# A change to a kernel

A Trainium2 kernel in Tile. Each change is traced through the code before it is run; then its result is given, and at the end why.

## The inputs

From the reference program:

~~~python
kernel_name = 'mk_adaln_ffn_d1_seqx_r4_7f282e'
_drawn_inputs = setup_inputs
def setup_inputs(seed: int=0):
    np.random.seed(seed)
    _w = jnp.asarray
    def _rec_inputs():
        import jax
        import jax.numpy as jnp
        _rk = jax.random.key(seed)
        x = -7.109e-05 + 0.9999 * jax.random.normal(jax.random.fold_in(_rk, 1), (32, 64, 1024), jnp.float32)
        _lenS = 64 - jax.random.randint(jax.random.fold_in(_rk, 7), (32,), 0, max(1, 64 // 4) + 1, jnp.int32)
        _lenS2 = 64 - jax.random.randint(jax.random.fold_in(_rk, 8), (32,), 0, max(1, 64 // 4) + 1, jnp.int32)
        itok_B_0_15 = jax.random.randint(jax.random.fold_in(_rk, 11), (32,), 0, 16, jnp.int32)
        return (x, itok_B_0_15)
    x, itok_B_0_15 = _rec_inputs()
    def _L0_cond_setup():
        import jax, jax.numpy as jnp
        import numpy as np
        B, C, T = (64, 64, 1024)
        S, D = (16, 64)
        key = jax.random.key(seed)
        k1, k2, k3 = jax.random.split(key, 3)
        x = jax.random.normal(k1, (B, C, T), dtype=jnp.float32)
        condition = jax.random.randint(k2, (B,), 0, S, dtype=jnp.int64)
        bound = float(np.sqrt(6.0 / C))
        weights = jax.random.uniform(k3, (S, C, D), dtype=jnp.float32, minval=-bound, maxval=bound)
        return {'x': x, 'condition': condition, 'weights': weights}
    _L0_cond_all = _L0_cond_setup()
    _L0_cond_in = {k: v for k, v in _L0_cond_all.items() if k in ('weights',)}
    del _L0_cond_all
    def _L0_ffn_setup():
        import jax, jax.numpy as jnp
        import numpy as np
        B, S, D, F = (4, 512, 1024, 4096)
        key = jax.random.key(seed)
        k = jax.random.split(key, 5)
        scale_in = 1.0 / np.sqrt(D)
        scale_out = 1.0 / np.sqrt(F)
        return {'input': jax.random.normal(k[0], (B, S, D), dtype=jnp.float32), 'inter_w': jax.random.normal(k[1], (D, F), dtype=jnp.float32) * scale_in, 'inter_b': jax.random.normal(k[2], (F,), dtype=jnp.float32) * 0.02, 'output_w': jax.random.normal(k[3], (F, D), dtype=jnp.float32) * scale_out, 'output_b': jax.random.normal(k[4], (D,), dtype=jnp.float32) * 0.02}
    _L0_ffn_all = _L0_ffn_setup()
    _L0_ffn_in = {k: v for k, v in _L0_ffn_all.items() if k in ('inter_w', 'inter_b', 'output_w', 'output_b')}
    del _L0_ffn_all
    return {'x': x, 'itok_B_0_15': itok_B_0_15, 'L0_cond_weights': _L0_cond_in['weights'], 'L0_ffn_inter_w': _L0_ffn_in['inter_w'], 'L0_ffn_inter_b': _L0_ffn_in['inter_b'], 'L0_ffn_output_w': _L0_ffn_in['output_w'], 'L0_ffn_output_b': _L0_ffn_in['output_b']}
def setup_inputs(seed=0):
    import zlib
    import numpy as np
    out = dict(_drawn_inputs(seed))
    spreads = {}
    factors = {'L0_ffn_inter_b': 5.585, 'L0_ffn_output_b': 3.976}
    for name, (base, spread) in spreads.items():
        noise = np.random.default_rng([zlib.crc32(name.encode()), seed]).standard_normal(out[name].shape)
        drawn = base * np.exp(spread * noise) if base else spread * noise
        out[name] = jnp.asarray(drawn.astype(out[name].dtype))
    for name, factor in factors.items():
        out[name] = (out[name] * factor).astype(out[name].dtype)
    return out
~~~

## The kernel

This version passes the check below.

~~~python
from contextlib import ExitStack
import concourse.bass as bass
import concourse.tile as tile
from concourse import mybir
from concourse.bass import ts
from concourse._compat import with_exitstack
F32 = mybir.dt.float32
I32 = mybir.dt.int32
AF = mybir.ActivationFunctionType
ALU = mybir.AluOpType
PSUM = bass.MemoryType.PSUM
DRAM = bass.MemoryType.DRAM
LEFT = {1: "11", 2: "12", 3: "s4", 4: "22", 5: "s1", 6: "s2", 7: "s3"}
RIGHT = {1: "11", 2: "21", 3: "22", 4: "t4", 5: "t1", 6: "t2", 7: "t3"}
OUTER = (1, 2, 6, 7, 4, 5, 3)
INNER = (
    (0, 1, "A", True, (0, 0)),
    (1, 2, "B", True, (0, 0)),
    (2, 5, "C", True, (1, 1)),
    (3, 6, "A", False, (0, 1)),
    (5, 3, "C", False, (0, 1)),
    (6, 7, "A", False, (1, 1)),
    (11, 4, "A", False, (1, 0)),
)
SUBS = ((0, 0), (0, 1), (1, 0), (1, 1))
STATE = {
    1: ((("X", None),), None),
    2: ((("D", "X"),), ("D", (0, 0))),
    6: ((("X", "X"),), None),
    7: ((("V", "X"),), None),
    4: ((("D", "V"),), ("D", (1, 0))),
    5: ((("V", "V"), ("X", "X")), ("V", (1, 1))),
    3: ((("X", "X"),), ("X", (0, 1))),
}
@with_exitstack
def kernel_body(
    ctx: ExitStack,
    tc: tile.TileContext,
    x: bass.AP,
    cond: bass.AP,
    cond_w: bass.AP,
    inter_w: bass.AP,
    inter_b: bass.AP,
    output_w: bass.AP,
    output_b: bass.AP,
    out: bass.AP,
):
    nc = tc.nc
    P = 128
    B, C, T = x.shape
    S, _, D = cond_w.shape
    F = inter_w.shape[1]
    assert 2 * C == P and 2 * D == P
    NR = B // 2
    NH = 2
    HR = NR // NH
    NK = T // P
    KQ = NK // 2
    W = 256
    NG = F // (8 * P)
    MAXP = 1024
    dram = ctx.enter_context(tc.tile_pool(name="dram", bufs=1, space=DRAM))
    YD = {"11": 0, "21": 1, "12": 2, "22": 3, "t1": 2, "t2": 4, "t3": 5, "t4": 6}
    y1_d = [dram.tile([P, KQ, 2 * W], F32, name=f"y1_d{n}") for n in range(7)]
    y1_t1 = dram.tile([P, KQ, 2 * W], F32, name="y1_t1")
    hs_d = [
        dram.tile([7, 2, 2, P, NG, 2, W], F32, name=f"hs_d{a}") for a in range(NH)
    ]
    w2t_d = dram.tile([4, 2, 2, P, NG, 2, W], F32, name="w2t_d")
    HS = {"11": 0, "12": 1, "22": 2, "s1": 3, "s2": 4, "s3": 5, "s4": 6}
    WT = {"t1": 0, "t2": 1, "t3": 2, "t4": 3}
    x_rows = x.rearrange("(i j) c t -> i (j c) t", j=2)
    out_rows = out.rearrange("(i j) c t -> i (j c) t", j=2)
    w1_v = inter_w.rearrange("(k p) f -> p k f", p=P)
    w2_v = output_w.rearrange("(s A a u p) n -> a A s u p n", A=2, a=2, u=2, p=P)
    table = cond_w.rearrange("s c d -> (s c) d")
    const = ctx.enter_context(tc.tile_pool(name="const", bufs=1))
    cond_sb = const.tile([P, B], I32, name="cond_sb")
    row_c = const.tile([P, NR], I32, name="row_c")
    rows = const.tile([P, NR], I32, name="rows")
    b1 = const.tile([P, F // P], F32, name="b1")
    wpool = ctx.enter_context(tc.tile_pool(name="w", bufs=6))
    cpool = ctx.enter_context(tc.tile_pool(name="c", bufs=14))
    left1 = ctx.enter_context(ExitStack())
    misc = left1.enter_context(tc.tile_pool(name="misc", bufs=2))
    w1i = left1.enter_context(tc.tile_pool(name="w1i", bufs=8))
    yq = ctx.enter_context(tc.tile_pool(name="yq", bufs=7, side="right"))
    right1 = ctx.enter_context(ExitStack())
    yia = right1.enter_context(tc.tile_pool(name="yia", bufs=3, side="right"))
    x0 = right1.enter_context(ExitStack())
    xpool = x0.enter_context(tc.tile_pool(name="x0", bufs=6, side="right"))
    wsel = x0.enter_context(tc.tile_pool(name="wsel", bufs=1, side="right")).tile(
        [P, NR, D], F32, name="wsel"
    )
    pst = ctx.enter_context(tc.tile_pool(name="pst", bufs=2, space=PSUM))
    psx_ctx = ctx.enter_context(ExitStack())
    psx = psx_ctx.enter_context(tc.tile_pool(name="psx", bufs=3, space=PSUM))
    late = {}
    steps = []
    def at(time, fn, *args):
        steps.append((time, len(steps), fn, args))
    def run():
        for _, _, fn, args in sorted(steps, key=lambda e: e[:2]):
            fn(*args)
        steps.clear()
    def add(eng, o, a, b, sub=False):
        eng.tensor_tensor(o, a, b, ALU.subtract if sub else ALU.add)
    def cut(t):
        n = t.shape[1]
        step = min(n, max(1, MAXP // t.shape[2]))
        return [slice(i, i + step) for i in range(0, n, step)]
    def pool_add(o, a, b, sub=False):
        for c in cut(o):
            add(nc.gpsimd, o[:, c, :], a[:, c, :], b[:, c, :], sub)
    uid = [0]
    def to_psum(src):
        uid[0] += 1
        t = pst.tile([P, 2, W], F32, tag="t", name=f"t{uid[0]}")
        t = t.rearrange("p k n -> p (k n)") if len(src.shape) == 2 else t
        nc.scalar.copy(t, src)
        return t
    def right_sums(time, get, gap=0.5):
        e = {}
        v = nc.vector
        def one():
            e.update(get())
            e["p"] = to_psum(e["12"])
        def two():
            add(v, e["t3"], e["22"], e["p"], sub=True)
        def three():
            add(v, e["t1"], e["p"], e["11"], sub=True)
            e["p"] = to_psum(e["11"])
        def four():
            add(v, e["t2"], e["p"], e["t3"])
            e["p"] = to_psum(e["21"])
        def five():
            add(v, e["t4"], e["p"], e["t2"], sub=True)
        for j, f in enumerate((one, two, three, four, five)):
            at(time + j * gap, f)
    def blk(q, a, b):
        return q[:, 2 * a : 2 * a + 2, ts(b, W)]
    def lblk(q, a, b):
        return blk(q, b, a)
    def start_rows():
        nc.sync.dma_start(cond_sb, cond[None, :].to_broadcast([P, B]))
        cond_v = cond_sb.rearrange("p (i j) -> p j i", j=2)
        for j in range(2):
            half = slice(j * C, (j + 1) * C)
            nc.gpsimd.iota(row_c[half, :], [[0, NR]], channel_multiplier=1)
        for j in range(2):
            half = slice(j * C, (j + 1) * C)
            nc.vector.scalar_tensor_tensor(
                rows[half, :], cond_v[half, j, :], float(C), row_c[half, :],
                op0=ALU.mult, op1=ALU.add,
            )
    def gather(i):
        nc.gpsimd.indirect_dma_start(
            out=wsel[:, i, :],
            out_offset=None,
            in_=table,
            in_offset=bass.IndirectOffsetOnAxis(ap=rows[:, i : i + 1], axis=0),
        )
    XT = {}
    def load_x(i):
        XT[i] = xpool.tile([P, T], F32, tag="x0", name=f"x0_{i}")
        nc.sync.dma_start(XT[i], x_rows[i])
    Y = {}
    Y_ORDER = ("11", "21", "t2", "t3", "t4", "12", "22")
    def new_y(a, n):
        Y[a, n] = yq.tile([P, KQ, 2 * W], F32, tag="yq", name=f"y{n}_{a}")
        if n == "12":
            Y[a, "t1"] = Y[a, n]
    YS = {}
    PY = {}
    def mix(i):
        py = psx.tile([P, 2, NK, D], F32, tag="py", name=f"py{i}")
        for k in range(NK):
            for j in range(2):
                half = slice(j * C, (j + 1) * C)
                nc.tensor.matmul(
                    py[:, j, k, :],
                    XT[i][half, ts(k, P)],
                    wsel[half, i, :],
                    start=True,
                    stop=True,
                )
        PY[i] = py
    def mixed(i):
        a, r = divmod(i, HR)
        Bo, c = divmod(r, HR // 2)
        if a == 0:
            dests = [Y[0, f"{ko + 1}{Bo + 1}"][:, :, ts(c, P)] for ko in range(2)]
        else:
            if c % 2 == 0:
                YS[i // 2] = misc.tile([P, NK, 2 * P], F32, tag="m8", name=f"ys{i}")
            dests = [YS[i // 2][:, ts(ko, KQ), ts(c % 2, P)] for ko in range(2)]
        for ko in range(2):
            o = dests[ko].rearrange("p k (j d) -> p k j d", j=2)
            v = PY[i][:, :, ts(ko, KQ), :].rearrange("p j k d -> p k j d")
            if ko == 0:
                nc.scalar.copy(o, v)
            else:
                nc.vector.tensor_copy(o, v)
    def store_y1(i):
        r = i - HR
        Bo, c = divmod(r, HR // 2)
        for ko in range(2):
            nc.sync.dma_start(
                y1_d[YD[f"{ko + 1}{Bo + 1}"]][:, :, ts(c // 2, 2 * P)],
                YS[i // 2][:, ts(ko, KQ), :],
            )
    def end_mix():
        x0.close()
        psx_ctx.close()
        late["yib"] = right1.enter_context(
            tc.tile_pool(name="yib", bufs=3, side="right", reuse_waits="tile")
        )
        late["acc"] = ctx.enter_context(
            tc.tile_pool(name="psacc", bufs=2, space=PSUM, reuse_waits="tile")
        )
    def outer_y0(k):
        return lambda: {n: Y[0, n][:, k, :] for n in ("11", "12", "21", "22", "t1", "t2", "t3", "t4")}
    def load_piece(k, e):
        raw = misc.tile([P, 4, 2 * W], F32, tag="m8", name=f"yr{k}")
        for j, n in enumerate(("11", "12", "21", "22")):
            nc.sync.dma_start(raw[:, j, :], y1_d[YD[n]][:, k, :])
            e[n] = raw[:, j, :]
    def piece_targets(k, e):
        t = misc.tile([P, 4, 2 * W], F32, tag="m8", name=f"yt{k}")
        e["t1"] = e["12"]
        for j, n in enumerate(("t2", "t3", "t4")):
            e[n] = t[:, j, :]
        return e
    def store_piece(k, e):
        for n in ("t1", "t2", "t3", "t4"):
            d = y1_t1 if n == "t1" else y1_d[YD[n]]
            nc.sync.dma_start(d[:, k, :], e[n])
    def load_y1(n):
        new_y(1, n)
        d = y1_t1 if n == "12" else y1_d[YD[n]]
        nc.sync.dma_start(Y[1, n], d)
    YI = {}
    def inner_y(a, p):
        q = Y[a, RIGHT[p]]
        pool = yia if p in (1, 2) else late["yib"]
        t = lambda n: pool.tile([P, 2, W], F32, tag=f"yi{p}", name=f"y{n}_{a}_{p}")
        YI[a, p] = {
            "11": blk(q, 0, 0),
            "21": blk(q, 1, 0),
            "22": blk(q, 1, 1),
            "12": blk(q, 0, 1),
            "t1": blk(q, 0, 1),
            "t2": t("i2"),
            "t3": t("i3"),
            "t4": t("i4"),
        }
        return YI[a, p]
    W1 = {}
    def load_w1(it, n):
        s = it % NG
        a, b = int(n[0]) - 1, int(n[1]) - 1
        t = wpool.tile([P, KQ, 4 * P], F32, tag="w", name=f"w{n}_{it}")
        nc.sync.dma_start(t, w1_v[:, ts(b, KQ), ts(2 * s + a, 4 * P)])
        W1[it, n] = t
    def outer_w1(it, n):
        l11, l12, l21, l22 = (W1[it, m] for m in ("11", "12", "21", "22"))
        if n in ("s3", "s2"):
            W1[it, n] = wpool.tile([P, KQ, 4 * P], F32, tag="w", name=f"w{n}_{it}")
        if n == "s3":
            pool_add(W1[it, n], l11, l21, sub=True)
        elif n == "s1":
            pool_add(l21, l21, l22)
            W1[it, n] = l21
        elif n == "s2":
            pool_add(W1[it, n], l21, l11, sub=True)
        else:
            pool_add(l12, l12, W1[it, "s2"], sub=True)
            W1[it, n] = l12
    WI = {}
    def inner_w1(it, p):
        q = W1[it, LEFT[p]]
        t = lambda n: w1i.tile([P, 2, W], F32, tag="w1i", name=f"w{n}_{it}_{p}")
        s1 = t("i1") if p in (1, 2, 6) else lblk(q, 1, 0)
        s3, s2, s4 = t("i3"), t("i2"), t("i4")
        if p in (1, 2, 6):
            pool_add(s1, lblk(q, 1, 0), lblk(q, 1, 1))
            pool_add(s2, s1, lblk(q, 0, 0), sub=True)
            pool_add(s4, lblk(q, 0, 1), s2, sub=True)
            pool_add(s3, lblk(q, 0, 0), lblk(q, 1, 0), sub=True)
        else:
            pool_add(s3, lblk(q, 0, 0), lblk(q, 1, 0), sub=True)
            pool_add(s1, lblk(q, 1, 0), lblk(q, 1, 1))
            pool_add(s2, s1, lblk(q, 0, 0), sub=True)
            pool_add(s4, lblk(q, 0, 1), s2, sub=True)
        WI[it, p] = {
            "11": lblk(q, 0, 0),
            "12": lblk(q, 0, 1),
            "22": lblk(q, 1, 1),
            "s1": s1,
            "s2": s2,
            "s3": s3,
            "s4": s4,
        }
    state = {}
    accs = {}
    touched = set()
    def product(blkno, q, nm, mm, operands):
        _, p, bank, start, _ = q
        if start:
            accs[blkno, bank] = late["acc"].tile(
                [P, 2, W], F32, tag=bank, name=f"{nm}{bank}{blkno}"
            )
        mm(accs[blkno, bank], *operands(LEFT[p], RIGHT[p]), start)
    def read(blkno, key, q, nm):
        _, p, bank, _, sub = q
        acc = accs[blkno, bank]
        for tgt, src in STATE[key[1]][0]:
            first = (blkno, tgt, sub) not in touched
            touched.add((blkno, tgt, sub))
            if first and src != tgt:
                t = cpool.tile([P, 2, W], F32, tag="c", name=f"{nm}{tgt}{blkno}_{sub[0]}{sub[1]}")
                if src is None:
                    nc.scalar.copy(t, acc)
                else:
                    add(nc.vector, t, acc, state[src, sub])
                state[tgt, sub] = t
            else:
                t = state[tgt, sub]
                add(nc.vector, t, acc, t)
    def plan_block(base, unit, blkno, key, nm, mm, operands):
        last = {}
        for q in INNER:
            at(base + q[0] * unit, product, blkno, q, nm, mm, operands)
            at(base + (q[0] + 1) * unit, read, blkno, key, q, nm)
            last[q[4]] = base + (q[0] + 1) * unit
        return last
    def mm1(acc, lt, rt, start):
        for u in range(2):
            for k in range(2):
                nc.tensor.matmul(
                    acc[:, u, :],
                    lt[:, k, ts(u, P)],
                    rt[:, k, :],
                    start=start and u == 0 and k == 0,
                    stop=k == 1,
                    skip_group_check=True,
                )
    def mm2(acc, lt, rt, start):
        n = lt.shape[1]
        for v in range(2):
            for k in range(n):
                nc.tensor.matmul(
                    acc[:, v, :],
                    lt[:, k, ts(v, P)],
                    rt[:, k, :],
                    start=start and v == 0 and k == 0,
                    stop=k == n - 1,
                    skip_group_check=True,
                )
    H = {}
    def gelu(it, fin, sub):
        s = it % NG
        t = state[fin[0], sub]
        H[it, fin, sub] = t
        for u in range(2):
            f = 8 * s + 4 * fin[1][0] + 2 * sub[0] + u
            nc.scalar.activation(
                t[:, u, :], t[:, u, :], AF.Gelu_apprx_tanh, bias=b1[:, f : f + 1]
            )
    def store_h(it, fin, n):
        a, s = divmod(it, NG)
        A, Bo = fin[1]
        nc.sync.dma_start(hs_d[a][HS[n], A, Bo, :, s, :, :], H[it, fin, n])
    def hidden(base, it, fin):
        v = nc.vector
        subs = {"11": (0, 0), "12": (1, 0), "21": (0, 1), "22": (1, 1)}
        e = {}
        def get(n):
            H[it, fin, n] = e[n] = H[it, fin, subs[n]]
        def new(n):
            H[it, fin, n] = e[n] = cpool.tile(
                [P, 2, W], F32, tag="c", name=f"h{n}_{it}_{fin[1][0]}{fin[1][1]}"
            )
        def do_gelu(n):
            gelu(it, fin, subs[n])
            get(n)
        def a1():
            e["p"] = to_psum(e["21"])
        def a2():
            new("s3")
            add(v, e["s3"], e["11"], e["p"], sub=True)
        def a3():
            add(v, e["21"], e["p"], e["22"])
            H[it, fin, "s1"] = e["s1"] = e["21"]
            e["p"] = to_psum(e["11"])
        def a4():
            new("s2")
            add(v, e["s2"], e["s1"], e["p"], sub=True)
        def a5():
            e["p"] = to_psum(e["12"])
            new("s4")
        def a6():
            add(v, e["s4"], e["p"], e["s2"], sub=True)
        for n, t in (("11", 2.9), ("21", 6.9), ("22", 7.9), ("12", 12.9)):
            at(base + t, do_gelu, n)
        at(base + 8.3, a1)
        at(base + 9.3, a2)
        at(base + 9.6, a3)
        at(base + 10.6, a4)
        at(base + 13.4, a5)
        at(base + 14.4, a6)
        for n, t in (
            ("11", 4.2), ("22", 9.2), ("s3", 10.5), ("s1", 11), ("s2", 12), ("12", 14.2), ("s4", 15.6),
        ):
            at(base + t, store_h, it, fin, n)
    def load_w2(piece, e):
        s, A, u = piece
        t = misc.tile([P, 2, 2, 2 * W], F32, tag="m8", name=f"w2p_{s}{A}{u}")
        for a in range(2):
            nc.sync.dma_start(
                t[:, a, :, :], w2_v[a, A, s, u].rearrange("p (b n) -> p b n", b=2)
            )
            for b in range(2):
                e[f"{a + 1}{b + 1}"] = t[:, a, b, :]
        e["t1"], e["t2"], e["t3"], e["t4"] = e["12"], e["11"], e["22"], e["21"]
    def store_w2(piece, e):
        s, A, u = piece
        for n, j in WT.items():
            nc.sync.dma_start(
                w2t_d[j, A, :, :, s, u, :].rearrange("q p n -> p q n"),
                e[n].rearrange("p (q n) -> p q n", q=2),
            )
    at(-60, start_rows)
    for i in range(NR):
        at(-50 + 0.1 * i, gather, i)
    for n in Y_ORDER:
        at(-45, new_y, 0, n)
    MIX = 1.4
    t0 = -NR * MIX - 1
    for i in range(NR):
        at(-40 + 0.1 * i if i < 6 else t0 + (i - 6) * MIX + 1.5, load_x, i)
        at(t0 + i * MIX, mix, i)
        at(t0 + i * MIX + 1.6, mixed, i)
        if i >= HR and i % 2 == 1:
            at(t0 + i * MIX + 3, store_y1, i - 1)
    at(-39, load_w1, 0, "11")
    at(-38, load_w1, 0, "12")
    at(t0 + 7 * MIX, load_w1, 0, "21")
    at(t0 + 8.6 * MIX, load_w1, 0, "22")
    at(-1, lambda: nc.sync.dma_start(b1, inter_b.rearrange("(f p) -> p f", p=P)))
    at(t0 + 15.01 * MIX + 1.6, end_mix)
    ty = t0 + 8 * MIX + 1.8
    for k in range(KQ):
        right_sums(ty + 2.2 * k, outer_y0(k))
    right_sums(ty + 2.2 * KQ, lambda: inner_y(0, 1))
    right_sums(ty + 2.2 * KQ + 2.4, lambda: inner_y(0, 2))
    tz = ty + 2.2 * KQ + 5
    for j, p in enumerate((6, 7, 4, 5, 3)):
        right_sums(max(tz, 1.5) + 7 * j, lambda p=p: inner_y(0, p))
    nit = NH * NG
    W_AT = {
        1: -5, "s3": -1.5, "s1": 1.2, 2: 4, "s2": 7, 6: 10, 7: 13, "s4": 18.2,
        4: 21, 5: 24, 3: 27,
    }
    W_LOAD = {"11": 13, "12": 27, "21": 34, "22": 41}
    w2_pieces = [(s, A, u) for s in range(NG) for A in range(2) for u in range(2)]
    for it in range(nit):
        a, s = divmod(it, NG)
        b0 = 49 * it
        if it > 0:
            for n, t in W_LOAD.items():
                at(b0 - 49 + t, load_w1, it, n)
        for n, t in W_AT.items():
            if it == 0:
                t = {1: -12, 2: -9, "s3": -7, "s1": -5}.get(n, t)
            if isinstance(n, str):
                at(b0 + t, outer_w1, it, n)
            else:
                at(b0 + t, inner_w1, it, n)
        for o, p in enumerate(OUTER):
            b = b0 + 7 * o
            plan_block(
                b, 1, 7 * it + o, (it, p), "f", mm1,
                lambda l, r, it=it, p=p, a=a: (WI[it, p][l], YI[a, p][r]),
            )
            fin = STATE[p][1]
            if fin is not None:
                hidden(b, it, fin)
            if it == NG:
                at(b - 49 + 13, load_y1, Y_ORDER[o])
                right_sums(b - 49 + 20, lambda p=p: inner_y(1, p), gap=0.8)
        pieces = []
        if it == 1:
            for k in range(KQ):
                e = {}
                t = b0 + 4 + 11 * k
                at(t, load_piece, k, e)
                right_sums(t + 5, lambda k=k, e=e: piece_targets(k, e), gap=0.8)
                at(t + 10.5, store_piece, k, e)
        elif it >= 2:
            n = -(-len(w2_pieces) // (nit - 2))
            for j in range(n):
                i = (it - 2) * n + j
                if i < len(w2_pieces):
                    e = {}
                    t = b0 + 8 + 8 * j
                    at(t - 6, load_w2, w2_pieces[i], e)
                    right_sums(t, lambda e=e: e, gap=0.8)
                    at(t + 5, store_w2, w2_pieces[i], e)
    end1 = 49 * nit
    U = 4
    at(end1 + 4.01, left1.close)
    at(end1 + 4.02, right1.close)
    def open2():
        late["ws"] = ctx.enter_context(tc.tile_pool(name="ws", bufs=4, reuse_waits="tile"))
        late["hs"] = ctx.enter_context(
            tc.tile_pool(name="hs", bufs=3, side="right", reuse_waits="tile")
        )
        late["xb"] = ctx.enter_context(
            tc.tile_pool(name="xb", bufs=6, side="right", reuse_waits="tile")
        )
        late["b2"] = ctx.enter_context(
            tc.tile_pool(name="b2", bufs=1, side="right", reuse_waits="tile")
        ).tile([P, T], F32, name="b2")
    at(end1 + 4.03, open2)
    at(end1 + 4.04, lambda: nc.sync.dma_start(late["b2"], output_b[None, :].to_broadcast([P, T])))
    RH = {}
    RW = {}
    def load_h(m, ab):
        a, o = divmod(m, 7)
        r, c = int(ab[0]) - 1, int(ab[1]) - 1
        t = yq.tile([P, NG, 2, W], F32, tag="yq", name=f"h{ab}_{m}")
        nc.sync.dma_start(t, hs_d[a][HS[LEFT[OUTER[o]]], c, r])
        RH[m, ab] = t.rearrange("p s u n -> p (s u) n")
    def load_v(m, ab):
        rn = RIGHT[OUTER[m % 7]]
        r, c = int(ab[0]) - 1, int(ab[1]) - 1
        t = wpool.tile([P, NG, 2, W], F32, tag="w", name=f"v{ab}_{m}")
        if rn in WT:
            nc.sync.dma_start(t, w2t_d[WT[rn], r, c])
        else:
            fo, no = int(rn[0]) - 1, int(rn[1]) - 1
            n0 = no * 2 * W + c * W
            for u in range(2):
                nc.sync.dma_start(
                    t[:, :, u, :],
                    w2_v[fo, r, :, u, :, n0 : n0 + W].rearrange("s p n -> p s n"),
                )
        RW[m, ab] = t.rearrange("p s u n -> p (s u) n")
    def sum_h(m, n):
        h = {ab: RH.get((m, ab)) for ab in ("11", "12", "21", "22")}
        if n == "s3":
            RH[m, n] = h["21"]
        else:
            RH[m, n] = late["hs"].tile([P, 2 * NG, W], F32, tag="hs", name=f"h{n}_{m}")
        o = RH[m, n]
        a, b, sub = {
            "s1": (h["21"], h["22"], False),
            "s2": (RH.get((m, "s1")), h["11"], True),
            "s4": (h["12"], RH.get((m, "s2")), True),
            "s3": (h["11"], h["21"], True),
        }[n]
        if m == 0:
            pool_add(o, a, b, sub)
        else:
            add(nc.vector, o, a, b, sub)
    def sum_v(m, n):
        w = {ab: RW.get((m, ab)) for ab in ("11", "12", "21", "22")}
        if n != "t1":
            RW[m, n] = late["ws"].tile([P, 2 * NG, W], F32, tag="ws", name=f"v{n}_{m}")
        if n == "t3":
            pool_add(RW[m, n], w["22"], w["12"], sub=True)
        elif n == "t1":
            pool_add(w["12"], w["12"], w["11"], sub=True)
            RW[m, n] = w["12"]
        elif n == "t2":
            pool_add(RW[m, n], RW[m, "t3"], w["11"])
        else:
            pool_add(RW[m, n], w["21"], RW[m, "t2"], sub=True)
    XB = {}
    def place(m, fin, sub):
        a = m // 7
        i0 = a * HR + sub[0] * (HR // 2) + fin[1][0] * 2
        n0 = fin[1][1] * 2 * W + sub[1] * W
        return slice(i0, i0 + 2), slice(n0, n0 + W)
    def load_xb(m, fin, sub):
        r, c = place(m, fin, sub)
        t = late["xb"].tile([P, 2, W], F32, tag="xb", name=f"xb{m}_{sub[0]}{sub[1]}")
        nc.sync.dma_start(t, x_rows[r, :, c].rearrange("v p n -> p v n"))
        XB[m, sub] = t
    def add_b2(m, fin, sub):
        _, c = place(m, fin, sub)
        for v in range(2):
            t = XB[m, sub][:, v, :]
            add(nc.gpsimd, t, t, late["b2"][:, c])
    def finish(m, fin, sub):
        t = state[fin[0], sub]
        add(nc.vector, t, t, XB[m, sub])
        H[m, sub] = t
    def store_out(m, fin, sub):
        r, c = place(m, fin, sub)
        nc.sync.dma_start(out_rows[r, :, c].rearrange("v p n -> p v n"), H[m, sub])
    for m in range(7 * NH):
        p = OUTER[m % 7]
        b = end1 + 7 * U * m
        def rel(t, first):
            return end1 + first if m == 0 else b + U * t
        for ab, t, f in (("22", -11, -36), ("12", -10.9, -23), ("11", -5.6, -10), ("21", -4.8, -8)):
            at(rel(t, f), load_v, m, ab)
        for ab, t, f in (("11", -7, -21), ("21", -6.9, -20.9), ("22", -6.8, -16.5), ("12", -5.5, -11)):
            at(rel(t, f), load_h, m, ab)
        for n, t, f in (("t3", -5.85, 4.1), ("t1", -4.4, 4.2), ("t2", -3, 4.3), ("t4", -1.6, 4.4)):
            at(rel(t, f), sum_v, m, n)
        for n, t, f in (("s1", -3.9, 4.05), ("s2", -2.9, 4.06), ("s4", -0.9, 4.35), ("s3", 0.1, 4.07)):
            at(rel(t, f), sum_h, m, n)
        last = plan_block(
            b, U, 7 * nit + m, (m, p), "s", mm2,
            lambda l, r, m=m: (RH[m, l], RW[m, r]),
        )
        fin = STATE[p][1]
        if fin is not None:
            for sub in SUBS:
                t = last[sub]
                late_sub = sub == (1, 0)
                at(b + (4.5 if late_sub else -1.6) * U, load_xb, m, fin, sub)
                at(b + (7 if late_sub else 0.6) * U, add_b2, m, fin, sub)
                at(t + 0.3, finish, m, fin, sub)
                at(t + 1.5, store_out, m, fin, sub)
    with tc.manual_schedule():
        run()
_INS = [
    "x",
    "itok_B_0_15",
    "L0_cond_weights",
    "L0_ffn_inter_w",
    "L0_ffn_inter_b",
    "L0_ffn_output_w",
    "L0_ffn_output_b",
]
_OUTS = [((32, 64, 1024), "float32")]
def kernel(**inputs):
    import numpy as _np
    import concourse.bacc as _bacc
    import concourse.tile as _tile
    from concourse import mybir as _mybir
    from concourse.bass_utils import run_bass_kernel_spmd as _run
    nc = _bacc.Bacc("TRN2", target_bir_lowering=False, num_devices=1)
    arrays, args = {}, []
    for name in _INS:
        a = _np.ascontiguousarray(inputs[name])
        arrays[f"in_{name}_dram"] = a
        args.append(
            nc.dram_tensor(
                f"in_{name}_dram", a.shape, _mybir.dt.from_np(a.dtype), kind="ExternalInput"
            ).ap()
        )
    for i, (shape, dtype) in enumerate(_OUTS):
        dt = _mybir.dt.from_np(_np.dtype(dtype))
        args.append(nc.dram_tensor(f"out_{i}_dram", shape, dt, kind="ExternalOutput").ap())
    with _tile.TileContext(nc) as tc:
        kernel_body(tc, *args)
    r = _run(nc, [arrays], core_ids=[0])
    got = tuple(r.results[0][f"out_{i}_dram"] for i in range(len(_OUTS)))
    return got[0]
~~~

## The check

Each version is built for the chip and then run in the instruction-level simulator with its race detector on. The run must end, and the outputs must be finite and agree with the reference within bounds. A version can fail by a data race, a semaphore race, a deadlock, NaN or inf, wrong values, a read of memory that it has not written, or a refusal by the build. The simulator fills memory that was never written with NaN and refuses most reads of bytes that still belong to an earlier tile. Tile gives a tile its slot at its first write; tiles of one tag take their slots in the order in which the code first writes them, while other ready work may be reordered; a deadlock over slots is found when the kernel is built.

## Change 1, to the kernel above

~~~diff
--- before.py
+++ after.py
@@ -75,10 +75,10 @@
     w2_v = output_w.rearrange("(s A a u p) n -> a A s u p n", A=2, a=2, u=2, p=P)
     table = cond_w.rearrange("s c d -> (s c) d")
     const = ctx.enter_context(tc.tile_pool(name="const", bufs=1))
-    cond_sb = const.tile([P, B], I32, name="cond_sb")
-    row_c = const.tile([P, NR], I32, name="row_c")
+    NL = 6
+    b1 = const.tile([P, F // P], F32, name="b1")
     rows = const.tile([P, NR], I32, name="rows")
-    b1 = const.tile([P, F // P], F32, name="b1")
+    wsel_l = const.tile([P, NL, D], F32, name="wsel_l")
     wpool = ctx.enter_context(tc.tile_pool(name="w", bufs=6))
     cpool = ctx.enter_context(tc.tile_pool(name="c", bufs=14))
     left1 = ctx.enter_context(ExitStack())
@@ -89,9 +89,10 @@
     yia = right1.enter_context(tc.tile_pool(name="yia", bufs=3, side="right"))
     x0 = right1.enter_context(ExitStack())
     xpool = x0.enter_context(tc.tile_pool(name="x0", bufs=6, side="right"))
-    wsel = x0.enter_context(tc.tile_pool(name="wsel", bufs=1, side="right")).tile(
-        [P, NR, D], F32, name="wsel"
-    )
+    early = x0.enter_context(tc.tile_pool(name="early", bufs=1, side="right"))
+    cond_sb = early.tile([P, B], I32, name="cond_sb")
+    row_c = early.tile([P, NR], I32, name="row_c")
+    wsel_e = early.tile([P, NR - NL, D], F32, name="wsel_e")
     pst = ctx.enter_context(tc.tile_pool(name="pst", bufs=2, space=PSUM))
     psx_ctx = ctx.enter_context(ExitStack())
     psx = psx_ctx.enter_context(tc.tile_pool(name="psx", bufs=3, space=PSUM))
@@ -153,17 +154,34 @@
                 rows[half, :], cond_v[half, j, :], float(C), row_c[half, :],
                 op0=ALU.mult, op1=ALU.add,
             )
+    def wsel(i):
+        return wsel_e[:, i, :] if i < NR - NL else wsel_l[:, i - (NR - NL), :]
     def gather(i):
         nc.gpsimd.indirect_dma_start(
-            out=wsel[:, i, :],
+            out=wsel(i),
             out_offset=None,
             in_=table,
             in_offset=bass.IndirectOffsetOnAxis(ap=rows[:, i : i + 1], axis=0),
         )
     XT = {}
+    FIRST = (2, 3, 6, 7, 0, 1, 4, 5)
     def load_x(i):
-        XT[i] = xpool.tile([P, T], F32, tag="x0", name=f"x0_{i}")
+        if i in FIRST[6:]:
+            if "x" not in XT:
+                XT["x"] = misc.tile([P, 2, T], F32, tag="m8", name="x0_m")
+            XT[i] = XT["x"][:, FIRST.index(i) - 6, :]
+        else:
+            XT[i] = xpool.tile([P, T], F32, tag="x0", name=f"x0_{i}")
         nc.sync.dma_start(XT[i], x_rows[i])
+    def warm():
+        z = misc.tile([P, 3 * P], F32, tag="m8", name="zeros")
+        nc.vector.memset(z, 0.0)
+        t = psx.tile([P, 2, NK, D], F32, tag="py", name="warm")
+        t = t.rearrange("p j k d -> p (j k d)")
+        for _ in range(12):
+            nc.tensor.matmul(
+                t[:, :W], z[:, :P], z[:, P:], start=True, stop=True
+            )
     Y = {}
     Y_ORDER = ("11", "21", "t2", "t3", "t4", "12", "22")
     def new_y(a, n):
@@ -172,19 +190,21 @@
             Y[a, "t1"] = Y[a, n]
     YS = {}
     PY = {}
-    def mix(i):
-        py = psx.tile([P, 2, NK, D], F32, tag="py", name=f"py{i}")
+    def mix(i, out=None):
+        if out is None:
+            py = psx.tile([P, 2, NK, D], F32, tag="py", name=f"py{i}")
+            out = [py[:, j] for j in range(2)]
         for k in range(NK):
             for j in range(2):
                 half = slice(j * C, (j + 1) * C)
                 nc.tensor.matmul(
-                    py[:, j, k, :],
+                    out[j][:, k, :],
                     XT[i][half, ts(k, P)],
-                    wsel[half, i, :],
+                    wsel(i)[half, :],
                     start=True,
                     stop=True,
                 )
-        PY[i] = py
+        PY[i] = out
     def mixed(i):
         a, r = divmod(i, HR)
         Bo, c = divmod(r, HR // 2)
@@ -196,11 +216,33 @@
             dests = [YS[i // 2][:, ts(ko, KQ), ts(c % 2, P)] for ko in range(2)]
         for ko in range(2):
             o = dests[ko].rearrange("p k (j d) -> p k j d", j=2)
-            v = PY[i][:, :, ts(ko, KQ), :].rearrange("p j k d -> p k j d")
-            if ko == 0:
-                nc.scalar.copy(o, v)
+            for j in range(2):
+                v = PY[i][j][:, ts(ko, KQ), :]
+                if ko == 0:
+                    nc.scalar.copy(o[:, :, j, :], v)
+                else:
+                    nc.vector.tensor_copy(o[:, :, j, :], v)
+    def load_later(i):
+        t = misc.tile([P, 2, T], F32, tag="m8", name=f"xl{i}")
+        XT[i] = t[:, 0, :]
+        YS[i] = t[:, 1, :].rearrange("p (k n) -> p k n", k=NK)
+        nc.sync.dma_start(XT[i], x_rows[i])
+    def mix_later(i):
+        tiles = [pst.tile([P, 2, W], F32, tag="t", name=f"pl{i}_{j}") for j in range(2)]
+        mix(i, [t.rearrange("p a (k d) -> p (a k) d", d=D) for t in tiles])
+    def mixed_later(i):
+        for j in range(2):
+            o = YS[i][:, :, ts(j, D)]
+            if j == 0:
+                nc.scalar.copy(o, PY[i][j])
             else:
-                nc.vector.tensor_copy(o, v)
+                nc.vector.tensor_copy(o, PY[i][j])
+    def store_later(i):
+        Bo, c = divmod(i - HR, HR // 2)
+        for ko in range(2):
+            nc.sync.dma_start(
+                y1_d[YD[f"{ko + 1}{Bo + 1}"]][:, :, ts(c, P)], YS[i][:, ts(ko, KQ), :]
+            )
     def store_y1(i):
         r = i - HR
         Bo, c = divmod(r, HR // 2)
@@ -218,8 +260,11 @@
         late["acc"] = ctx.enter_context(
             tc.tile_pool(name="psacc", bufs=2, space=PSUM, reuse_waits="tile")
         )
-    def outer_y0(k):
-        return lambda: {n: Y[0, n][:, k, :] for n in ("11", "12", "21", "22", "t1", "t2", "t3", "t4")}
+    def outer_y0(a, b):
+        return lambda: {
+            n: blk(Y[0, n], a, b)
+            for n in ("11", "12", "21", "22", "t1", "t2", "t3", "t4")
+        }
     def load_piece(k, e):
         raw = misc.tile([P, 4, 2 * W], F32, tag="m8", name=f"yr{k}")
         for j, n in enumerate(("11", "12", "21", "22")):
@@ -431,32 +476,44 @@
                 e[n].rearrange("p (q n) -> p q n", q=2),
             )
     at(-60, start_rows)
-    for i in range(NR):
-        at(-50 + 0.1 * i, gather, i)
+    at(-59, warm)
+    order = FIRST + (8, 9)
+    for j, i in enumerate(order[:8]):
+        at(-50 + 0.1 * j, gather, i)
     for n in Y_ORDER:
         at(-45, new_y, 0, n)
-    MIX = 1.4
-    t0 = -NR * MIX - 1
-    for i in range(NR):
-        at(-40 + 0.1 * i if i < 6 else t0 + (i - 6) * MIX + 1.5, load_x, i)
-        at(t0 + i * MIX, mix, i)
-        at(t0 + i * MIX + 1.6, mixed, i)
-        if i >= HR and i % 2 == 1:
-            at(t0 + i * MIX + 3, store_y1, i - 1)
-    at(-39, load_w1, 0, "11")
+    MIX = 1.15
+    t0 = -len(order) * MIX - 0.7
+    for j, i in enumerate(order):
+        t = t0 + j * MIX
+        at(-40 + 0.1 * j if j < 8 else t0 + (j - 6) * MIX + 1.5, load_x, i)
+        at(t, mix, i)
+        at(t + MIX + 0.4, mixed, i)
+    at(t0 + 10 * MIX + 1, store_y1, 8)
+    at(-39.65, load_w1, 0, "11")
     at(-38, load_w1, 0, "12")
-    at(t0 + 7 * MIX, load_w1, 0, "21")
-    at(t0 + 8.6 * MIX, load_w1, 0, "22")
+    at(-37, load_w1, 0, "21")
+    at(-36, load_w1, 0, "22")
     at(-1, lambda: nc.sync.dma_start(b1, inter_b.rearrange("(f p) -> p f", p=P)))
-    at(t0 + 15.01 * MIX + 1.6, end_mix)
-    ty = t0 + 8 * MIX + 1.8
-    for k in range(KQ):
-        right_sums(ty + 2.2 * k, outer_y0(k))
-    right_sums(ty + 2.2 * KQ, lambda: inner_y(0, 1))
-    right_sums(ty + 2.2 * KQ + 2.4, lambda: inner_y(0, 2))
-    tz = ty + 2.2 * KQ + 5
+    at(t0 + 10 * MIX + 0.42, end_mix)
+    ty = t0 + 4 * MIX + 1.5
+    right_sums(ty, outer_y0(0, 1))
+    right_sums(ty + 2.3, lambda: inner_y(0, 1))
+    for j, (n, b) in enumerate(((0, 0), (1, 0), (1, 1))):
+        right_sums(ty + 4.6 + 2.3 * j, outer_y0(n, b))
+    right_sums(ty + 11.5, lambda: inner_y(0, 2))
     for j, p in enumerate((6, 7, 4, 5, 3)):
-        right_sums(max(tz, 1.5) + 7 * j, lambda p=p: inner_y(0, p))
+        right_sums(7 * (j + 2) - 4.5, lambda p=p: inner_y(0, p))
+    at(-9, gather, 8)
+    at(-9, gather, 9)
+    later = (11.6, 13.9, 21.8, 26.2, 33, 40)
+    for j, t in enumerate(later):
+        i = NR - NL + j
+        at(7.5 + 3 * j, gather, i)
+        at(max(t - 6, later[j - 2] + 3.3 if j > 1 else 2), load_later, i)
+        at(t, mix_later, i)
+        at(t + 1.4, mixed_later, i)
+        at(t + 3.2, store_later, i)
     nit = NH * NG
     W_AT = {
         1: -5, "s3": -1.5, "s1": 1.2, 2: 4, "s2": 7, 6: 10, 7: 13, "s4": 18.2,
@@ -472,7 +529,7 @@
                 at(b0 - 49 + t, load_w1, it, n)
         for n, t in W_AT.items():
             if it == 0:
-                t = {1: -12, 2: -9, "s3": -7, "s1": -5}.get(n, t)
+                t = {1: -10, 2: -8, "s3": -7, "s1": -5}.get(n, t)
             if isinstance(n, str):
                 at(b0 + t, outer_w1, it, n)
             else:
@@ -493,7 +550,7 @@
         if it == 1:
             for k in range(KQ):
                 e = {}
-                t = b0 + 4 + 11 * k
+                t = b0 + 5 + 10.8 * k
                 at(t, load_piece, k, e)
                 right_sums(t + 5, lambda k=k, e=e: piece_targets(k, e), gap=0.8)
                 at(t + 10.5, store_piece, k, e)
@@ -605,7 +662,7 @@
         b = end1 + 7 * U * m
         def rel(t, first):
             return end1 + first if m == 0 else b + U * t
-        for ab, t, f in (("22", -11, -36), ("12", -10.9, -23), ("11", -5.6, -10), ("21", -4.8, -8)):
+        for ab, t, f in (("22", -11, -36), ("12", -10.9, -23), ("11", -5.6, -14), ("21", -4.8, -9)):
             at(rel(t, f), load_v, m, ab)
         for ab, t, f in (("11", -7, -21), ("21", -6.9, -20.9), ("22", -6.8, -16.5), ("12", -5.5, -11)):
             at(rel(t, f), load_h, m, ab)
~~~

### Trace

1. The hunks in order.
 - Const pool: `cond_sb` and `row_c` leave, `wsel_l` [P,6,64] enters.
 - Right side: the `wsel` pool becomes `early` (`cond_sb`, `row_c`, `wsel_e` [P,10,64]).
 - `wsel(i)` picks a tile; `load_x` puts rows 4 and 5 into one `misc` tile; `warm` adds 12 zero matmuls.
 - `mix` takes an optional output; `mixed` copies per j.
 - New `load_later`, `mix_later`, `mixed_later`, `store_later` use tags `m8` and `t` for i=10..15.
 - `outer_y0` goes by 256-column block instead of by k row.
 - Timeline: new order, `MIX`, `t0`, loads, `end_mix`, right sums and later mixes. `inner_w1` moves to -10 and -8, pieces to 5+10.8k, and two `load_v` times change.

2. Does space still fit?
 - Left at phase 1: const 128+64+1536=1728, w 49152, c 28672, misc 16384, w1i 16384; sum 112320.
 - Right before `end_mix`: yq 57344, yia 12288, x0 24576, early 128+64+2560=2752; sum 96960. Total 209280.
 - Right after `end_mix`: yq 57344, yia 12288, yib 15×2048=30720; sum 100352. Total 212672.
 - The Trainium skill's SBUF page gives 224 KiB less 16 KiB of descriptor scratch, about 208 KiB, or about 212,800 bytes. That leaves about 150 bytes: tight, but inside. Rounding `rows` up to 128 bytes still leaves about 90.
 - Phase 2: left 1728+49152+28672+32768=112320, right 98304. This is smaller.

3. PSUM: `pst` has 2 banks and `psx` 3×2, so 8. After `psx_ctx.close()`, `psacc` has 3 tags × 2. `warm` takes tag `py` with the same shape and writes `t[:, :W]`, 1 KiB of one bank. Its `z` is memset over all 384 columns, so nothing unwritten is read.

4. Early order. NR=16, HR=8, t0=-11.5-0.7=-12.2. Row 2 mixes at -12.2, row 5 at -4.15, row 8 at -3.0 and row 9 at -1.85. The last `mixed` is at -0.30 and `end_mix` at -0.28, so every reader of `x0`, `early` and `psx` is issued before the close. The first `product` needs `late["acc"]` at 0; the first yib user runs at 9.5. Gathers 8 and 9 are at -9, before their mixes.

5. x0 slots: rows 2,3,6,7,0,1 take six. Row 8 loads at -8.4, after mix(2) at -12.2; row 9 at -7.25, after mix(3) at -11.05. Rows 4 and 5 write halves 0 and 1 of `x0_m`, and `XT[i][half, ts(k, P)]` stays in the row's half.

6. Does blockwise `outer_y0` read complete data? Block (0,1) is columns 256..511, i.e. c=2,3: rows 2,3 (Bo 0) and 6,7 (Bo 1). The last of these is mixed at t0+5.0, and ty=t0+6.1=-6.1. Then `inner_y(0, 1)` at -3.8 overwrites `blk(q, 0, 1)` of Y11 with t1. The outer sums of that same block ended at -4.1, so the original was already consumed. Y11's blocks (0,0) and (1,0) come from rows 0,1, mixed by -4.9. Of the other outer blocks at -1.5, 0.8 and 3.1, the first two need rows 4,5, mixed by -2.6, and all three read Y11 blocks that inner leaves alone. `inner_y(0, 2)` at 5.4 overwrites Y21 block (0,1) after all outer sums end at 5.1. The four (a,b) blocks cover KQ×512 once.

7. Are the sums ready for products? p=2 has t4 at 7.4 and uses it at 18. p=6 sums run 9.5..11.5 for base 14, and p=3 sums 37.5..39.5 for base 42. Each precedes its use.

8. `pst` has two slots and `mix_later` takes both; can another tile be live across it? Mix windows [t, t+1.4] are 11.6–13.0, 13.9–15.3, 21.8–23.2, 26.2–27.6, 33–34.4 and 40–41.4. Right sums are live 9.5–11.5, 16.5–18.5, 23.5–25.5, 30.5–32.5 and 37.5–39.5, and the early ones end at 7.4. `hidden` at base 7 is live 15.3–17.6 and 20.4–21.4; at base 28, 36.3–38.6 and 41.4–42.4; at base 35, from 43.3. Two borders touch: 15.3 and 41.4.

9. At 15.3, `mixed_later` has 13.9+1.4 and `a1` has 7+8.3. Both round to the double 15.300000000000000711. At 41.4, 40+1.4 and 28+13.4 both round to the double just below 41.4. Sorting by `e[:2]` then uses the registration index; the later loop registers before the `for it` loop, so the reads go out before `to_psum` asks for a slot. No ACT instruction waits on one behind it.

10. `m8` has two slots: zeros, x0_m, ys8 (written -1.45, stored 0.3). The xl loads are at 5.6, 7.9, 15.8, 20.2, 27 and 34; their stores at 14.8, 17.1, 25.0, 29.4, 36.2 and 43.2. xl12 at 15.8 follows the store at 14.8, xl13 at 20.2 the one at 17.1, xl14 at 27 the one at 25.0 and xl15 at 34 the one at 29.4. Pieces begin at 54; each frees at +10.5, before the next at +10.8. The sync queue never waits on its own later entry.

11. Later data. Gathers at 7.5+3j (7.5..22.5) precede mixes 11.6..40. The pl tile viewed as `p (a k) d` is [P,8,64], and `ts(j, D)` places j in columns 64j. `ts(c, P)` in `y1_d` equals the old `ts(c // 2, 2 * P)` plus `ts(c % 2, P)`. i=10 gives Bo 0, c 2; i=15 gives Bo 1, c 3. Every part of `y1_d` that `load_piece` reads is written before piece loads at 54. Keys YS[4] and YS[10..15] do not collide.

12. Banks: the PSUM page warns about two row tiles in one bank. Here half j writes `out[j]`, one bank per j, in both `mix` forms. In `mixed_later`, ScalarE and VectorE read different banks. In `mixed` they share a bank within one tile, which bank-level dependency tracking serializes. Each K=64 matmul is a complete group with `start=True` on its own columns, so clearing bits loses nothing.

13. `load_v` for m=0 falls at b0+13, 26, 35 and 40 of it=7. Slots free after: tile 11 about 11, s2 at 25, s3 at 32 and tile 22 at 39. Each load follows a freed slot. `load_w1` 21 and 22 at -37 and -36 take the third and fourth of six slots.

14. Weighing: no unordered or unwritten access was found. The riskiest new access is `mix_later` taking both `pst` slots, closed by the tie order of `sorted(steps, key=lambda e: e[:2])`. The narrow space margin is the remaining doubt. The forecast is a pass.

Verdict before the run: it passes the check (chance of passing: 85 in 100).

### Result

The version passed the check. It also gave the right result on a Trainium2 chip.

## Why change 1 passed

A near version deadlocked:

~~~text
DeadlockException: Deadlock detected!
Tile yr1_1341 (needed by I-1342, InstDMACopy from kernel.py::271) is waiting for a slot of tag 'm8' of pool 'misc' (bufs=2); all of that tag's slots are held by yr0_1230, yt0_1285.
Tile wi4_1_5_1430 (needed by I-1434, InstTensorTensor from kernel.py::108) is waiting for a slot of tag 'w1i' of pool 'w1i' (bufs=8); all of that tag's slots are held by wi2_1_4_1390, wi2_1_5_1429, wi2_1_7_1300, wi3_1_4_1389, wi3_1_5_1428, wi3_1_7_1299, wi4_1_4_1391, wi4_1_7_1301.
If the tiles on a line above must be live at the same time, raise bufs= for their tag or give some of them another tag.
  line 717, in kernel: with _tile.TileContext(nc) as tc:
~~~

From that version to this one:

~~~diff
--- before.py
+++ after.py
@@ -551,5 +551,5 @@
             for k in range(KQ):
                 e = {}
-                t = b0 + 6 + 10 * k
+                t = b0 + 5 + 10.8 * k
                 at(t, load_piece, k, e)
                 right_sums(t + 5, lambda k=k, e=e: piece_targets(k, e), gap=0.8)
~~~

The easiest place to break was the two-slot tag `m8` of `misc` in iteration 1. Each piece holds both slots: `raw` (`yr`), and `t` (`yt`) from `piece_targets`. Both stay live until `store_piece`, which stores `e["12"]` inside `raw` as `t1` and the three sums in `yt`. Loads and stores both go out on `nc.sync`, and `run()` under `tc.manual_schedule()` emits them sorted by time.

In the near version `t = b0 + 6 + 10 * k` puts the load of piece 1 at 49+16=65. The store of piece 0 comes at 55+10.5=65.5. The load therefore stands ahead of the store that would free its slots. The message shows exactly this: `yr1` waits while `yr0` and `yt0` hold both slots. The `w1i` line is likely the knock-on stall, since the message does not link the two.

With `t = b0 + 5 + 10.8 * k` the store of piece 0 is at 64.5 and the next load at 64.8. The last store, at 96.9, precedes the first `load_w2` at 100. The earlier passing kernel had a step of 11, also above 10.5.

The deciding rule is that, under `tc.manual_schedule()` and with both on one queue, a load needing a slot must be emitted after the store that frees it. The order comes from the code and the held slots from the message.

The trace in hindsight. Step 10 decided it: "each frees at +10.5, before the next at +10.8" is the very margin whose loss stopped the near version. Recounting gives the same 212672 bytes against about 212,800, the same ties at 15.3 and 41.4, and the same `w` slot releases at 11, 25, 32 and 39. Step 10 did not compare the last piece's store, 96.9, with `load_w2` at 100; that order also holds. The result settles the doubt about the narrow space margin, and the build found no slot deadlock over `pst`. The trace named no second fault.

To carry over. When a manually ordered loop's period changes and each trip fills every slot of a tag, check that the period exceeds the delay from a trip's first load to the store that releases its slots, above all when both go out on one queue.
